# A change to a kernel

A Trainium2 kernel in raw Bass. Each change is traced through the code before it is run; then its result is given, and at the end why.

## The inputs

From the reference program:

~~~python
kernel_name = 'mk_lm_tower_d1_tok_ids256_r4_4aa2df'
~~~

The reference program's inputs, by name, type and shape:

~~~text
x: int32 [128, 128]
L0_tok_spans0: int32 [1024, 4]
L0_tok_spans1: int32 [1024, 4]
L0_tok_spans2: int32 [1024, 4]
L0_tok_emb_table: float32 [8000, 192]
L0_tok_w_down: float32 [192, 64]
L0_tok_b_down: float32 [64]
L0_tok_wc1: float32 [64, 256]
L0_tok_bc1: float32 [256]
L0_tok_wc2: float32 [256, 64]
L0_tok_bc2: float32 [64]
L0_attn_time_w: float32 [512]
L0_attn_time_mix_k: float32 [1, 1, 64]
L0_attn_time_mix_v: float32 [1, 1, 64]
L0_attn_time_mix_r: float32 [1, 1, 64]
L0_attn_Wk: float32 [64, 64]
L0_attn_Wv: float32 [64, 64]
L0_attn_Wr: float32 [64, 64]
L0_attn_Wo: float32 [64, 64]
L0_ffn_Wq_pk: float32 [64, 512]
L0_ffn_pk_keys: float32 [2, 64, 8, 32]
L0_ffn_Wq: float32 [64, 512]
L0_ffn_keys_table: float32 [32768, 64]
L0_ffn_values_table: float32 [32768, 64]
L0_ffn_Wo: float32 [512, 64]
~~~

## The kernel

This version passes the check below. Parts that the changes do not touch are left out, as marked.

~~~python
from contextlib import ExitStack
import concourse.bass as bass
from concourse import mybir
import numpy as np
F32 = mybir.dt.float32
BF16 = mybir.dt.bfloat16
I32 = mybir.dt.int32
U32 = mybir.dt.uint32
U16 = mybir.dt.uint16
ALU = mybir.AluOpType
ACT = mybir.ActivationFunctionType
AX = mybir.AxisListType
P = 128
B, T, C = 128, 128, 64
N_TOK = B * T
VOCAB, D_EMB = 8000, 192
# ... lines 17 to 19 left out
HEADS, KEYS, TOPK = 8, 64, 16
# ... lines 21 to 25 left out
BLOCK = 4
BT = BLOCK * T
DENSE, PICKED = 6, 2
UNITS = (B // BLOCK) * DENSE
CI, CJ = 16, 8
NI, NJ = KEYS // CI, KEYS // CJ
CHUNKS = NI * NJ
# ... lines 33 to 38 stand in the diff
LOAD_HALF = 16 * (NI + NJ // 2 + 1)
TABLES = 16 * (DENSE * 2 * NJ * NI + 2 * PICKED)
CODE = 32
GROUP = P // TOPK
TILES = T // GROUP
GATHERS = PICKED * TILES
LUMP = 16
GROUPS = GATHERS // LUMP
RELAY = PICKED * T
# ... lines 48 to 63 left out
def wait(eng, sem, value):
    if isinstance(value, int) and value <= 0:
        return
    eng.wait_ge(sem, value)
def tower(nc, x, spans0, spans1, spans2, emb_table, w_down, b_down, wc1, bc1, wc2, bc2,
# ... lines 69 to 71 left out
    with ctx:
        def sb(name, shape, dt):
            return ctx.enter_context(nc.sbuf_tensor(name, shape, dt))
        def pb(name):
            return ctx.enter_context(nc.psum_tensor(name, [P, 512], F32))
# ... lines 77 to 80 left out
        buf_d = dram("buf_d", (N_TOK, C), F32)
# ... lines 82 to 86 left out
        kv_d = dram("kv_d", (B // BLOCK * HEADS, P, BT), F32)
        h1_d = dram("h1_d", (B, T, C), F32)
        xn_d = dram("xn_d", (B, C, T), F32)
# ... lines 90 to 94 left out
        combo = scratch_s[:, 0:8192].bitcast(BF16).rearrange("p (c t) -> p c t", c=CHUNKS)
        picks = scratch_s[:, 8192:8192 + GATHERS * P].rearrange("p (g n d) -> p g n d", g=PICKED, n=TILES)
        table = table_s[:, :].rearrange("p (c d) -> p c d", c=CHUNKS)
# ... lines 98 to 104 left out
        emb_t = scratch_s[:, 0:4 * 4 * D_EMB].rearrange("p (k j d) -> p k j d", k=4, j=4)
        meanT = scratch_s[:, 3072:3072 + 1024]
        eT1 = scratch_s[:, 4096:4096 + 4 * P]
        eT2 = scratch_s[:, 5120:5120 + 4 * P]
        same = scratch_s[:, 6144:6144 + 1024]
# ... lines 110 to 112 left out
        hidT = scratch_s[:, 11776:11776 + 2048].rearrange("p (m n) -> p m n", m=2)
# ... lines 114 to 116 left out
        id_f = sb("id_f", [P, P], F32)
# ... lines 118 to 123 left out
        causal = sb("causal", [P, P], F32)
        sel_s = sb("sel_s", [ROWS, P], BF16)
        sel_d = sb("sel_d", [ROWS, P], BF16)
# ... lines 127 to 136 left out
        wc1_t = scratch_s[:, 14848:14848 + 256]
# ... lines 138 to 144 left out
        rowbufs = [table_s[:, 0:4096], scratch_s[:, 8192:8192 + 4096]]
# ... lines 146 to 149 left out
        wq_t = sb("wq_t", [C, HEADS * C], F32)
        wo_f = sb("wo_f", [P, HEADS, C], F32)
# ... lines 152 to 159 left out
        sp_m = sb("sp_m", [P, ROUNDS, 8, SPAN], F32)
        tg_f = sb("tg_f", [P, ROUNDS, 8], F32)
        tg_n = sb("tg_n", [P, ROUNDS, 8], F32)
# ... lines 163 to 170 stand in the diff
        stats = sb("stats", [P, 6], F32)
        mv = sb("mv", [P, 2], F32)
        rstd = sb("rstd", [P, 1], F32)
# ... lines 174 to 178 left out
        xxT = sb("xxT", [P, T], F32)
# ... lines 180 to 212 left out
        count = sb("count", [P, DENSE, TOPK], F32)
        resid = sb("resid", [P, 2, DENSE, KEYS], F32)
        vals = sb("vals", [P, 2, PICKED, TOPK], F32)
        spread = sb("spread", [P, 2 * PICKED, GROUP, TOPK], F32)
        gidx = sb("gidx", [P, 2, GATHERS], U32)
        gweight = sb("gweight", [P, 2, GATHERS, GROUP], F32)
# ... lines 219 to 240 stand in the diff
        tgt_in dup_ok buf_w src_in0 src_in1 masked summed mean_ok mean_tr mean_c hid_mm hid_ok comp_mm
        comp_ok scat_ok prep_step pk_tr pk_c pk_step pk_ok mix_ok toep_tr toep_c toep_mm toep_ok pick_c
        tab_w combo_in0 combo_in1 scores_ready test_ready exp_ready weights_ready pv_done kv_ready kv_w
        h0_in norm_step ve_ok lnv_ok guess_ok newton rstd_ok xn2_ok xn2_tr xxT_ok kvr_mm kclip_ok
        er_ok k_ok kv_ok scan_mm den_step rwkv_ok rw_tr rwT_ok proj_mm h1_ok xn_ok xn_tr xnT_ok h1_w xn_w
# ... lines 246 to 248 left out
        pair_eq pair_mul fold_step spread_ok relay_mm gidx_ok gweight_ok order_ok gmm gkv_ok gkv_w
        rows_tr rows_c rows_w c_in q_mm q_ok
# ... lines 251 to 253 left out
        S = {n: sem(n) for n in names}
# ... lines 255 to 259 left out
        def _(sp):
# ... lines 261 to 284 left out
            sp.dma_start(tw_d[0:1, :], time_w[None, TIME_LEN - T:]).then_inc(S["tw_w"], 16)
            sp.wait_ge(S["consts"], 17)
            sp.dma_start(tw_d[1:2, :], junk[0:1, 0:T]).then_inc(S["tw_w"], 16)
# ... lines 288 to 294 left out
            for r in range(ROUNDS):
                sp.dma_start(tgt_row[:, r], tgt_d[r:r + 1, :].to_broadcast([P, N_SPAN])).then_inc(
                    S["tgt_in"], 16)
            def order_tables(lo, hi):
                with sp.Fori(lo, hi) as h:
                    for kv, tab in enumerate((keys_v, vals_v)):
                        for j in range(CJ):
                            for i2 in range(NI):
                                sp.dma_start(
# ... lines 304 to 318 stand in the diff
                wait(sp, S["pv_done"], done)
                sp.dma_start(table[:, k * HALF:(k + 1) * HALF], tab_d[head, :, k * HALF:(k + 1) * HALF, :]).then_inc(
                    S[f"combo_in{k}"], 16)
                if k == 0:
                    sp.wait_ge(S["rows_w"], rows)
                for g in range(NI):
                    src = rows_d[u, g * SIDE0_ROWS:(g + 1) * SIDE0_ROWS, :]
                    dst = combo[0:SIDE0_ROWS].rearrange("p (gj gi) t -> p gj gi t", gi=NI)[
                        :, k * (NJ // 2):(k + 1) * (NJ // 2), g, :]
                    sp.dma_start(dst, src[:, None, :].to_broadcast([SIDE0_ROWS, NJ // 2, BT])).then_inc(
                        S[f"combo_in{k}"], 16)
                for g in range(k * (NJ // 2), (k + 1) * (NJ // 2)):
                    src = rows_d[u, SIDE_ROWS + g * SIDE1_ROWS:SIDE_ROWS + (g + 1) * SIDE1_ROWS, :]
                    sp.dma_start(combo[SIDE0_ROWS:ROWS, g * NI:(g + 1) * NI, :],
                                 src[:, None, :].to_broadcast([SIDE1_ROWS, NI, BT])).then_inc(
                        S[f"combo_in{k}"], 16)
            def store_unit(m, x):
                if isinstance(m, int):
                    at = 4 * m - m % 2 + x
                else:
                    at = sp.snap(4 * m - m % 2 + x)
                sp.wait_ge(S["kv_ready"], 3 * m + x + 1)
                sp.dma_start(kv_d[bass.ds(at, 1)].rearrange("a p t -> (a p) t"), kv_out[:, :]).then_inc(S["kv_w"], 16)
            def load_next(q, par, m, w, rows):
# ... lines 343 to 350 stand in the diff
                    sp.dma_start(h0[:, :], buf_d[0:T, :]).then_inc(S["h0_in"], 16)
                if Bb and not opening and par == 0:
# ... lines 353 to 366 stand in the diff
                    sp.dma_start(kv_d[bass.ds(gb, PICKED), :, bass.ds(gq, T)].rearrange(
                        "h p t -> p h t"), kv_g[:, :, :]).then_inc(S["gkv_w"], 16)
                if F:
                    sp.wait_ge(S["h1_ok"], b + 1)
                    nb = snap((b + 1) % B)
                    sp.dma_start(h0[:, :], buf_d[bass.ds(nb * T, T), :]).then_inc(S["h0_in"], 16)
                    sp.dma_start(h1_d[bass.ds(b, 1)].rearrange("a t c -> (a t) c"), h1[:, :]).then_inc(S["h1_w"], 16)
                if Bb and par == 1:
                    store_unit(m, 1)
                if Bb:
                    load_next(1, par, m, w, 16 * t if Tl else 16 * B)
                if F:
                    sp.wait_ge(S["xnT_ok"], b + 1)
                    sp.dma_start(xn_d[bass.ds(b, 1)].rearrange("a c t -> (a c) t"), xnT[:, :]).then_inc(S["xn_w"], 16)
                if Tl:
                    sp.wait_ge(S["rows_c"], ROW_GROUPS * (t + 1))
                    dst = rows_d[bass.ds(tb * DENSE, DENSE), :, bass.ds(tq * T, T)].rearrange(
                        "h (k p) t -> p (h k) t", p=P)
                    sp.dma_start(dst, rowsT.rearrange("p (k t) -> p k t", t=T)).then_inc(S["rows_w"], 16)
                if Bb and par == 0:
                    store_unit(m, 0)
                if (Bb and not last) or first:
                    if first:
# ... lines 390 to 398 stand in the diff
            sp.wait_ge(S["out_w"], 16 * B)
            sp.wait_ge(S["kv_w"], 16 * UNITS)
            sp.wait_ge(S["gkv_w"], 16 * B)
            sp.wait_ge(S["tab_w"], TABLES)
            sp.wait_ge(S["rows_w"], 16 * B)
            sp.wait_ge(S["h1_w"], 16 * B)
            sp.wait_ge(S["xn_w"], 16 * B)
        @block.gpsimd
        def _(pool):
            g = nc.gpsimd
            cs = S["consts"]
            g.memset(id_f[:, :], 0.0).then_inc(cs, 1)
# ... lines 411 to 413 left out
            g.memset(causal[:, :], 0.0).then_inc(cs, 1)
            g.memset(sel_s[:, :], 0.0).then_inc(cs, 1)
            g.memset(sel_d[:, :], 0.0).then_inc(cs, 1)
            g.memset(order_p[:, :], 0.0).then_inc(cs, 1)
            g.memset(junk[:, 0:T], 0.0).then_inc(cs, 1)
# ... lines 419 to 443 left out
            for m, s0, s1 in ((sel_s, (0, CI, 2 * CI), (SIDE0_ROWS, SIDE0_ROWS + CJ, SIDE0_ROWS + 2 * CJ)),
                              (sel_d, (3 * CI,), (SIDE0_ROWS + 3 * CJ,))):
                v = m[:, :].rearrange("r (j i) -> r j i", i=CI)
                for base, pat in [(s, [[0, CJ], [-1, CI]]) for s in s0] + [(s, [[-1, CJ], [0, CI]]) for s in s1]:
                    pool.wait_ge(cs, n)
                    g.affine_select(out=v, in_=v, pattern=pat, compare_op=ALU.not_equal, fill=1.0,
                                    base=-base, channel_multiplier=1).then_inc(cs, 1)
                    n += 1
            pool.wait_ge(S["ids_ok"], 1)
            for n in range(P // 4):
                wait(pool, S["emb_tr"], n - 3)
                for j in range(4):
                    g.indirect_dma_start(emb_t[:, n % 4, j, :], None, emb_table,
                                         bass.IndirectOffsetOnAxis(ids_u[:, 4 * n + j:4 * n + j + 1], 0)).then_inc(
                        S[f"emb_in{n % 4}"], 16)
            pool.wait_ge(S["buf_w"], 32)
            pool.wait_ge(S["span_ok"], 1)
            for r in range(ROUNDS):
# ... lines 462 to 464 left out
                for m in range(8):
                    for s in range(SPAN):
                        g.indirect_dma_start(src_t[:, m, s, :], None, buf_d,
                                             bass.IndirectOffsetOnAxis(sp_u[:, r, m, s:s + 1], 0)).then_inc(
                            S[f"src_in{m // 4}"], 16)
                pool.wait_ge(S["dup_ok"], 1)
                for hf in range(2):
                    pool.wait_ge(S[f"src_in{hf}"], 16 * 16 * (r + 1))
                for m in range(8):
                    if m % 4 == 0:
                        pool.wait_ge(S["comp_ok"], 2 * r + m // 4 + 1)
                    g.indirect_dma_start(buf_d, bass.IndirectOffsetOnAxis(tg_u[:, r, m:m + 1], 0),
# ... lines 477 to 483 stand in the diff
                for q in range(GROUPS):
                    h, first = q // (GROUPS // PICKED), q % (GROUPS // PICKED) * LUMP
                    if q:
                        hb, nb = (q * LUMP - 1) // TILES, (q * LUMP - 1) % TILES
                        pool.wait_ge(S[f"pick{hb}_in{nb // 8}"], 128 * t + 16 * (nb % 8 + 1))
                    wait(pool, S["order_ok"], GROUPS * (t - 1) + q + 1)
                    if first == 0:
                        wait(pool, S["gmm"], PICKED * (t - 1) + h + 1)
                    g.tensor_tensor(order_p[:, q:q + 1], order_p[:, GROUPS:], order_p[:, GROUPS:], ALU.add).then_inc(
                        S["order_ok"], 1)
                    for n in range(first, first + LUMP):
                        at = h * TILES + n
                        g.indirect_dma_start(picks[:, h, n, :], None, pick_d[h],
                                             bass.IndirectOffsetOnAxis(gidx[:, par, at:at + 1], 0)).then_inc(
                            S[f"pick{h}_in{n // 8}"], 16)
            run_windows(pool, window)
        @block.tensor
        def _(pe):
            mm, tr = nc.tensor.matmul, nc.tensor.transpose
            def fence(column):
                mm(column, id_b[:, :], id_b[:, 0:1], start=True, stop=True)
# ... lines 505 to 512 left out
            for n in range(2 * HEADS):
                wait(pe, S["pk_step"], n)
                k, r = n // 4, (n % 4) * D_KEY
                last = mm(PD[n // HEADS][0:C, (n % HEADS) * KEYS:(n % HEADS + 1) * KEYS],
# ... lines 517 to 519 left out
            tr(PO[:, 0:P], toep_raw, id_f[:, :]).then_inc(S["toep_tr"], 1)
            pe.wait_ge(S["toep_c"], 1)
            mm(PO[:, P:2 * P], toep_mid, flip, start=True, stop=True).then_inc(S["toep_mm"], 1)
            with pe.Fori(0, P // 16) as i:
                for k in range(4):
# ... lines 525 to 531 stand in the diff
                    pe.wait_ge(S["emb_c2"], n + 1)
                    for j in range(4):
                        mm(XA[:, j * C:(j + 1) * C], eT1[:, j * P:(j + 1) * P], wd1, start=True, stop=False)
                        last = mm(XA[:, j * C:(j + 1) * C], eT2[0:C + 1, j * P:(j + 1) * P],
                                  wd2[0:C + 1], start=False, stop=True)
                    last.then_inc(S["emb_mm"], 1)
                    pe.wait_ge(S["emb_out"], n + 1)
# ... lines 539 to 541 left out
            for n in range(2 * ROUNDS):
                hf, first = n % 2, 4 * (n % 2)
                pe.wait_ge(S["mean_ok"], n + 1)
                for m in range(4):
                    last = tr((XA, XC)[hf][0:C, m * P:(m + 1) * P], mean_t[:, first + m, :], id_f[:, :])
# ... lines 547 to 553 stand in the diff
                for m in range(first, first + 4):
                    o = XO[:, m * C:(m + 1) * C]
                    for k in range(2):
                        mm(o, hidT[:, k, m * P:(m + 1) * P], wc2_t[:, k, :], start=k == 0, stop=False)
                    last = mm(o, ones_r[0:1, :], bc2_t[0:1, :], start=False, stop=True)
                last.then_inc(S["comp_mm"], 1)
            pe.wait_ge(S["comp_ok"], 2 * ROUNDS)
            pe.wait_ge(S["pick_c"], 3)
            def unit_of(j, par, m):
                return 3 * m + (3 * par + j // HALF) // 2
# ... lines 564 to 577 stand in the diff
                    w, j, m, par = w - 1, j + PER, m - (1 - par), 1 - par
                c = place_of(j, par)
# ... lines 580 to 586 stand in the diff
                    if gather_slot(n) != (s if t is b else s + SLOTS):
                        continue
                    h, at = n // TILES, n % TILES
                    if n == 0:
                        pe.wait_ge(S["gweight_ok"], b + 1)
                        wait(pe, S["gkv_ok"], b)
                    if at % 8 == 0:
                        pe.wait_ge(S[f"pick{h}_in{at // 8}"], 128 * (b + 1))
                        fence(GO[:, n * GROUP:n * GROUP + 1])
                    ins = mm(GO[:, n * GROUP:(n + 1) * GROUP], picks[:, h, at, :], gweight[:, par, n, :],
# ... lines 597 to 599 left out
            def front(s, b):
                if s == 7:
                    pe.wait_ge(S["xn2_ok"], b + 1)
                    wait(pe, S["sim_ok"], 2 * b)
                    wait(pe, S["rows_c"], ROW_GROUPS * (b - 1))
# ... lines 605 to 634 left out
            def tail(s, t, F):
                if s == 19:
                    pe.wait_ge(S["spread_ok"], t + 1)
                    wait(pe, S["gkv_ok"], t)
# ... lines 639 to 643 left out
                if s in (40, 42, 44):
                    n = (s - 40) // 2
                    if n == 0:
                        pe.wait_ge(S["tree_step"], TREE * (t + 1))
                        pe.wait_ge(S["low_ok"], 2 * (t + 1))
                        if F:
# ... lines 650 to 652 left out
                    fence(XA[:, 0:1])
                    for j in range(8):
                        m = 8 * n + j
# ... lines 656 to 714 stand in the diff
                        front(s, t + 1)
                    if Tl:
# ... lines 717 to 728 stand in the diff
            a = nc.scalar.activation
            act.wait_ge(S["pk_tr"], 1)
            a(pkqT, PG[0][:, 0:256].rearrange("p (k c) -> p k c", k=4), ACT.Copy).then_inc(S["pk_c"], 1)
            a(keysT, PG[1][:, 0:256].rearrange("p (k c) -> p k c", k=4), ACT.Copy).then_inc(S["pk_c"], 1)
            for n in range(2):
                act.wait_ge(S["pk_step"], HEADS * (n + 1))
                a(pk_m[:, n * 512:(n + 1) * 512], PD[n][0:C, :], ACT.Copy).then_inc(S["pk_ok"], 1)
            act.wait_ge(S["toep_tr"], 1)
            a(toep_mid, PO[:, 0:P], ACT.Copy).then_inc(S["toep_c"], 1)
            act.wait_ge(S["toep_mm"], 1)
            a(toepT[:, :], PO[:, P:2 * P], ACT.Copy).then_inc(S["toep_ok"], 1)
            for hf in range(2):
                with act.Fori(0, P // 32) as i:
# ... lines 742 to 748 stand in the diff
            for n in range(2 * ROUNDS):
                hf = n % 2
                act.wait_ge(S["mean_tr"], n + 1)
# ... lines 752 to 764 stand in the diff
                a(kv_out[:, :], PO[:, :], ACT.Copy).then_inc(S["kv_ready"], 1)
            def gather_out(t):
                act.wait_ge(S["gmm"], PICKED * t)
                wait(act, S["gkv_w"], 16 * (t - 1))
                a(kv_g[:, :, :], GO[:, 0:RELAY].rearrange("p (h t) -> p h t", h=PICKED), ACT.Copy).then_inc(S["gkv_ok"], 1)
            def root(n):
                a(lnv[:, :], vareps[:, :], ACT.Ln).then_inc(S["lnv_ok"], 1)
                act.wait_ge(S["lnv_ok"], n + 1)
                a(guess[:, :], lnv[:, :], ACT.Exp, scale=-0.5).then_inc(S["guess_ok"], 1)
            def front(s, b):
# ... lines 775 to 777 left out
                if s == 8:
                    act.wait_ge(S["xn2_tr"], b + 1)
                    a(xxT[0:C, :], XA[0:C, 0:P], ACT.Copy).then_inc(S["xxT_ok"], 1)
                    a(xxT[C:P, 1:T], XA[C:P, 0:T - 1], ACT.Copy).then_inc(S["xxT_ok"], 1)
# ... lines 782 to 806 left out
            def tail(s, t):
# ... lines 808 to 810 left out
                if s == 13:
# ... lines 812 to 814 left out
                    a(zinv[:, :], lnz0[:, :], ACT.Exp, scale=-1.0).then_inc(S["zinv_ok"], 1)
                if s in (19, 24):
                    if s == 19:
                        act.wait_ge(S["shifted_ok"], 2 * (t + 1))
                        wait(act, S["rows_tr"], ROW_GROUPS * t)
# ... lines 820 to 822 left out
                    for side, pt in enumerate((parts0, parts1)):
                        a(pt[:, :, :, part, :], resid[:, side].rearrange("p h (g i) -> p h g i", i=(CI, CJ)[side]),
                          ACT.Copy).then_inc(S[("high_ok", "mid_ok")[part]], 1)
                if s in (41, 43, 45):
                    n = (s - 41) // 2
                    act.wait_ge(S["rows_tr"], ROW_GROUPS * t + n + 1)
                    if n == 0:
# ... lines 830 to 869 stand in the diff
                    if F:
                        front(s, t + 1)
# ... lines 872 to 878 stand in the diff
        @block.vector
        def _(dve):
# ... lines 881 to 883 left out
            def fence(chain):
                v.tensor_copy(fence_t[:, chain:chain + 1], fence_t[:, 3:4])
# ... lines 886 to 939 left out
            for n in range(2 * ROUNDS):
                r, hf = n // 2, n % 2
                g = slice(4 * hf, 4 * hf + 4)
                src, mean = src_t[:, g], mean_t[:, g]
                dve.wait_ge(S[f"src_in{hf}"], 16 * 16 * (r + 1))
                v.tensor_tensor(src, src, sp_m[:, r, g, :, None].to_broadcast([P, 4, SPAN, C]),
                                ALU.mult).then_inc(S["masked"], 1)
                dve.wait_ge(S["masked"], n + 1)
                v.tensor_tensor(src[:, :, 0:2], src[:, :, 0:2], src[:, :, 2:4], ALU.add).then_inc(S["summed"], 1)
                dve.wait_ge(S["summed"], 2 * n + 1)
                v.tensor_tensor(mean, src[:, :, 0], src[:, :, 1], ALU.add).then_inc(S["summed"], 1)
                dve.wait_ge(S["summed"], 2 * n + 2)
                v.tensor_tensor(mean, mean, n_in[:, r, g, None].to_broadcast([P, 4, C]), ALU.mult).then_inc(
                    S["mean_ok"], 1)
                dve.wait_ge(S["comp_mm"], n + 1)
                wait(dve, S["scat_ok"], 128 * r)
                v.tensor_copy(comp_t[:, g], XO[:, hf * 256:(hf + 1) * 256].rearrange(
                    "p (g d) -> p g d", g=4)).then_inc(S["comp_ok"], 1)
            dve.wait_ge(S["pick_c"], 3)
# ... lines 959 to 966 stand in the diff
                    dve.wait_ge(S["guess_ok"], n + 1)
                    v.tensor_scalar(newt[:, 0:1], vareps[:, :], guess[:, :], guess[:, :], ALU.mult,
                                    ALU.mult).then_inc(S["newton"], 1)
                if k == 1:
                    dve.wait_ge(S["newton"], 2 * n + 1)
                    v.tensor_scalar(newt[:, 1:2], newt[:, 0:1], -0.5, 1.5, ALU.mult, ALU.add).then_inc(
                        S["newton"], 1)
                if k == 2:
                    dve.wait_ge(S["newton"], 2 * n + 2)
                    v.tensor_scalar(rstd[:, :], newt[:, 1:2], guess[:, :], None, ALU.mult).then_inc(S["rstd_ok"], 1)
# ... lines 977 to 1124 left out
            def tail(s, t, par):
# ... lines 1126 to 1237 left out
                if s == 37:
                    dve.wait_ge(S["tree_step"], TREE * t + 9)
                    wait(dve, S["rows_tr"], ROW_GROUPS * t)
                    for side, pt in enumerate((parts0, parts1)):
# ... lines 1242 to 1244 left out
                if s == 21:
                    dve.wait_ge(S["relay_mm"], t + 1)
                    wait(dve, S["gmm"], PICKED * (t - 1))
                    v.tensor_copy(gidx[:, par, :], GO[:, RELAY:RELAY + GATHERS]).then_inc(S["gidx_ok"], 1)
                    v.tensor_tensor(gweight[:, par], GO[:, RELAY + GATHERS:RELAY + 2 * GATHERS, None].to_broadcast(
# ... lines 1250 to 1279 stand in the diff
                    if Bb and j is not None:
                        chunk_mask(j, w)
                    if F:
                        front(s, t + 1)
# ... lines 1284 to 1311 stand in the diff
        "L0_attn_Wr", "L0_attn_Wo", "L0_ffn_Wq_pk", "L0_ffn_pk_keys", "L0_ffn_Wq", "L0_ffn_keys_table",
        "L0_ffn_values_table", "L0_ffn_Wo"]
def kernel(**inputs):
# ... lines 1315 to 1320 left out
    out = nc.dram_tensor("out_h", (B, T, C), F32, kind="ExternalOutput").ap()
# ... lines 1322 to 1324 left out
~~~

## The check

Each version is built for the chip and then run in the instruction-level simulator with its race detector on. The run must end, and the outputs must be finite and agree with the reference within bounds. A version can fail by a data race, a semaphore race, a deadlock, NaN or inf, wrong values, a read of memory that it has not written, or a refusal by the build. The simulator fills memory that was never written with NaN and refuses most reads of bytes that still belong to an earlier tile.

## Change 1, to the kernel above

~~~diff
--- before.py
+++ after.py
@@ -33,6 +33,10 @@
 SLOTS = 2 * CHUNKS
 HALF = CHUNKS // 2
 PER = CHUNKS * DENSE // BLOCK
+PSN, LOOK, PDN, LAG = 2, 2, 2, 2
+ED, WD = 4, 6
+ATT_GROUPS = 4
+ATT_SLOTS = (8, 21, 34, 47)
 SIDE0_ROWS, SIDE1_ROWS = 4 * CI, 4 * CJ
 ROWS = SIDE0_ROWS + SIDE1_ROWS
 SIDE_ROWS = 4 * KEYS
@@ -163,8 +167,8 @@
         tg_u = sb("tg_u", [P, ROUNDS, 8], U32)
         dup = sb("dup", [P, ROUNDS, 8], F32)
         n_in = sb("n_in", [P, ROUNDS, 8], F32)
-        E = sb("E", [P, 2, BT], F32)
-        W = sb("W", [P, 4, BT], F32)
+        E = sb("E", [P, ED, BT], F32)
+        W = sb("W", [P, WD, BT], F32)
         kv_out = sb("kv_out", [P, BT], F32)
         kv_g = sb("kv_g", [P, PICKED, T], F32)
         h0 = sb("h0", [P, C], F32)
@@ -219,22 +223,22 @@
         kv_c = sb("kv_c", [P, HEADS, T], F32)
         xnT_c = sb("xnT_c", [C, T], F32)
         h1_c = sb("h1_c", [P, C], F32)
-        qT = sb("qT", [C, 4, T], F32)
-        att = sb("att", [P, 4, T], F32)
-        attT = sb("attT", [P, 4, T], F32)
-        vo = sb("vo", [P, 4, C], F32)
-        nmax = sb("nmax", [P, 4], F32)
-        asum = sb("asum", [P, 4], F32)
-        rsum = sb("rsum", [P, 4], F32)
+        qT = sb("qT", [C, HEADS, T], F32)
+        att = sb("att", [P, 2, T], F32)
+        attT = sb("attT", [P, 2, T], F32)
+        vo = sb("vo", [P, 2, C], F32)
+        nmax = sb("nmax", [P, 2], F32)
+        asum = sb("asum", [P, 2], F32)
+        rsum = sb("rsum", [P, 2], F32)
         res = sb("res", [P, C], F32)
-        PS = pb("ps_s")
-        PD = [pb("ps_d0"), pb("ps_d1")]
+        banks = [pb(f"ps_{n}") for n in range(PSN + PDN)]
+        PS, PD = banks[:PSN], banks[PSN:]
         PO = pb("ps_o")
         XA = pb("ps_a")
         XC = pb("ps_c")
-        XO = pb("ps_x")
         GO = pb("ps_g")
-        PG = [PS, GO]
+        PG, PH = [PS[0], GO], PD
+        XO = PO
         XAb = XA[:, :].bitcast(BF16)
         names = """loads_w loads_p loads_q loads_x loads_sp emb_in0 emb_in1 emb_in2 emb_in3 emb_tr
         emb_c1 emb_c2 emb_mm emb_out consts ids_ok sp_ok span_ok tw_w tw_in tgt_w
@@ -304,15 +308,15 @@
                                     tab_d[h, j * CI:(j + 1) * CI].rearrange(
                                         "i (g i2) d -> i g i2 d", i2=NI)[:, :, i2, kv * C:(kv + 1) * C],
                                     tab[h, j, :, :, i2, :]).then_inc(S["tab_w"], 16)
+            for hf in range(2):
+                sp.wait_ge(S["emb_out"], (P // 8) * (hf + 1))
+                sp.dma_start(buf_d.rearrange("(p j) d -> p (j d)", p=P)[:, hf * 4096:(hf + 1) * 4096],
+                             rowbufs[hf]).then_inc(S["buf_w"], 16)
             for g in range(PICKED):
                 for kv, tab in enumerate((keys_table, values_table)):
                     sp.dma_start(pick_d[g][:, kv * C:(kv + 1) * C],
                                  tab[(DENSE + g) * NUM_KV:(DENSE + g + 1) * NUM_KV, :]).then_inc(S["tab_w"], 16)
             order_tables(0, DENSE)
-            for hf in range(2):
-                sp.wait_ge(S["emb_out"], (P // 8) * (hf + 1))
-                sp.dma_start(buf_d.rearrange("(p j) d -> p (j d)", p=P)[:, hf * 4096:(hf + 1) * 4096],
-                             rowbufs[hf]).then_inc(S["buf_w"], 16)
             def snap(value):
                 return value if isinstance(value, int) else sp.snap(value)
             def load_half(u, head, k, done, rows):
@@ -343,8 +347,8 @@
                 x, k = (3 * par + 1 + q) // 2, (par + 1 + q) % 2
                 pair, x = (m + 1, 0) if x == 3 else (m, x)
                 load_half(snap(3 * pair + x), snap(pair % 2 * 3 + x), k, PER * w + HALF * q, rows)
-            def window(t, par, m, F, Tl, Gp, Bb, Cc, first=False, opening=False, last=False):
-                b, w, c = t + 1, t - 4, t - 8
+            def window(t, par, m, F, Tl, Gp, Bb, Ld, Cc, first=False, opening=False, last=False):
+                b, w, c = t + 1, t - 4, t - 9
                 tb, tq = snap(t // BLOCK), snap(t % BLOCK)
                 if F and isinstance(b, int) and b == 0:
                     sp.wait_ge(S["scat_ok"], ROUNDS * 8 * 16)
@@ -353,14 +357,6 @@
                     store_unit(m - 1, 2)
                 if Bb:
                     load_next(0, par, m, w, 16 * t if Tl else 16 * B)
-                if Cc:
-                    for stored in ("h1_w", "xn_w", "gkv_w"):
-                        sp.wait_ge(S[stored], 16 * (c + 1))
-                    sp.dma_start(h1_c[:, :], h1_d[bass.ds(c, 1)].rearrange("a t c -> (a t) c")).then_inc(S["c_in"], 16)
-                    sp.dma_start(xnT_c[:, :], xn_d[bass.ds(c, 1)].rearrange("a c t -> (a c) t")).then_inc(S["c_in"], 16)
-                    sp.wait_ge(S["kv_w"], 48 * m if Bb else 16 * UNITS)
-                    sp.dma_start(kv_c[:, :, :], kv_d[bass.ds((tb - 2) * HEADS, HEADS), :, bass.ds(tq * T, T)].rearrange(
-                        "h p t -> p h t")).then_inc(S["c_in"], 16)
                 if Gp:
                     gb, gq = snap((t - 1) // BLOCK * HEADS + DENSE), snap((t - 1) % BLOCK * T)
                     sp.wait_ge(S["gkv_ok"], t)
@@ -390,9 +386,22 @@
                         sp.wait_ge(S["tab_w"], TABLES)
                         sp.wait_ge(S["pk_ok"], 2)
                     load_next(2, par, m, w, 16 * t + 16 if Tl else 16 * B)
+                if Ld:
+                    at, full = snap(t - 8), snap(16 * (t - 7))
+                    if Cc:
+                        groups = snap(ATT_GROUPS * (t - 8))
+                        sp.wait_ge(S["vo_mm"], groups)
+                    for stored in ("h1_w", "xn_w", "gkv_w"):
+                        sp.wait_ge(S[stored], full)
+                    sp.dma_start(xnT_c[:, :], xn_d[bass.ds(at, 1)].rearrange("a c t -> (a c) t")).then_inc(S["c_in"], 16)
+                    sp.wait_ge(S["kv_w"], 48 * m if Bb else 16 * UNITS)
+                    sp.dma_start(kv_c[:, :, :], kv_d[bass.ds((tb - 2) * HEADS, HEADS), :, bass.ds(tq * T, T)].rearrange(
+                        "h p t -> p h t")).then_inc(S["c_in"], 16)
                 if Cc:
-                    sp.wait_ge(S["res_ok"], 2 * c + 2)
+                    sp.wait_ge(S["res_ok"], c + 1)
                     sp.dma_start(out[bass.ds(c, 1)].rearrange("a t c -> (a t) c"), res[:, :]).then_inc(S["out_w"], 16)
+                if Ld:
+                    sp.dma_start(h1_c[:, :], h1_d[bass.ds(at, 1)].rearrange("a t c -> (a t) c")).then_inc(S["c_in"], 16)
                 if last:
                     store_unit(m, 2)
             run_windows(sp, window)
@@ -477,7 +486,7 @@
                                          comp_t[:, m, :], None, bounds_check=N_TOK - 1,
                                          oob_is_err=False).then_inc(S["scat_ok"], 16)
             pool.wait_ge(S["tab_w"], TABLES)
-            def window(t, par, m, F, Tl, Gp, Bb, Cc, first=False, opening=False, last=False):
+            def window(t, par, m, F, Tl, Gp, Bb, Ld, Cc, first=False, opening=False, last=False):
                 if not Tl:
                     return
                 pool.wait_ge(S["gidx_ok"], t + 1)
@@ -525,7 +534,7 @@
                     n = 4 * i + k
                     pe.wait_ge(S[f"emb_in{k}"], 64 * (i + 1))
                     for j in range(4):
-                        tr(PS[:, j * P:(j + 1) * P], emb_t[:, k, j, 0:P], id_f[:, :])
+                        tr(PS[0][:, j * P:(j + 1) * P], emb_t[:, k, j, 0:P], id_f[:, :])
                         last = tr(PD[0][0:C, j * P:(j + 1) * P], emb_t[:, k, j, P:D_EMB], id_f[:, :])
                     last.then_inc(S["emb_tr"], 1)
                     pe.wait_ge(S["emb_c1"], n + 1)
@@ -547,7 +556,7 @@
                 last.then_inc(S["mean_tr"], 1)
                 pe.wait_ge(S["mean_c"], n + 1)
                 for m in range(2):
-                    mm((PG, PD)[m][hf][:, :], wc1_t[0:C + 1, m * P:(m + 1) * P],
+                    mm((PG, PH)[m][hf][:, :], wc1_t[0:C + 1, m * P:(m + 1) * P],
                        meanT[0:C + 1, hf * 512:(hf + 1) * 512], start=True, stop=True).then_inc(S["hid_mm"], 1)
                 pe.wait_ge(S["hid_ok"], 2 * (n + 1))
                 wait(pe, S["comp_ok"], n)
@@ -564,14 +573,17 @@
             def place_of(j, par):
                 return (par + j // HALF) % 2 * HALF + j % HALF
             def chunk_scores(j, w, par, m):
+                if j >= PER:
+                    w, j, m, par = w + 1, j - PER, m + par, 1 - par
                 c = place_of(j, par)
                 if j % HALF == 0:
                     pe.wait_ge(S[f"combo_in{c // HALF}"], LOAD_HALF * (unit_of(j, par, m) + 1))
-                wait(pe, S["exp_ready"], PER * w + j)
-                mm(PS[:, :], sel_s[:, :], combo[0:ROWS, c, :], start=True, stop=True).then_inc(S["scores_ready"], 1)
+                wait(pe, S["exp_ready"], PER * w + j - PSN + 1)
+                mm(PS[j % PSN][:, :], sel_s[:, :], combo[0:ROWS, c, :], start=True, stop=True).then_inc(
+                    S["scores_ready"], 1)
             def chunk_test(j, w, par):
-                wait(pe, S["weights_ready"], PER * w + j - 1)
-                mm(PD[j % 2][:, :], sel_d[:, :], combo[0:ROWS, place_of(j, par), :], start=True, stop=True).then_inc(
+                wait(pe, S["weights_ready"], PER * w + j - PDN + 1)
+                mm(PD[j % PDN][:, :], sel_d[:, :], combo[0:ROWS, place_of(j, par), :], start=True, stop=True).then_inc(
                     S["test_ready"], 1)
             def chunk_sum(j, w, par, m):
                 if j < 0:
@@ -580,7 +592,7 @@
                 if c == 0:
                     wait(pe, S["kv_ready"], unit_of(j, par, m))
                 pe.wait_ge(S["weights_ready"], PER * w + j + 1)
-                mm(PO[:, :], table[:, c, :], W[:, j % 4, :], start=c == 0, stop=c == CHUNKS - 1).then_inc(
+                mm(PO[:, :], table[:, c, :], W[:, j % WD, :], start=c == 0, stop=c == CHUNKS - 1).then_inc(
                     S["pv_done"], 1)
             def gathered(s, t, b, par):
                 for n in range(GATHERS):
@@ -656,59 +668,60 @@
                         last = tr(XAb[:, j * P:(j + 1) * P], parts[:, m * P:(m + 1) * P], id_b[:, :])
                     last.then_inc(S["rows_tr"], 1)
             def attend(s, c):
-                for hg, base in ((0, 12), (1, 30)):
-                    n = 2 * c + hg
+                for q, at in ((0, 1), (1, 5)):
+                    if s == at:
+                        if q == 0:
+                            pe.wait_ge(S["c_in"], 48 * (c + 1))
+                            wait(pe, S["res_ok"], c)
+                        else:
+                            pe.wait_ge(S["q_ok"], 2 * c + 1)
+                        fence(XC[:, 0:1])
+                        for h in range(4):
+                            last = mm(XC[0:C, h * T:(h + 1) * T], wq_t[:, (4 * q + h) * C:(4 * q + h + 1) * C],
+                                      xnT_c[:, :], start=True, stop=True)
+                        last.then_inc(S["q_mm"], 1)
+                for hg, base in enumerate(ATT_SLOTS):
+                    n = ATT_GROUPS * c + hg
                     if s == base:
                         if hg == 0:
-                            pe.wait_ge(S["c_in"], 48 * (c + 1))
-                        wait(pe, S["attT_ok"], n)
+                            pe.wait_ge(S["q_ok"], 2 * c + 2)
+                        else:
+                            pe.wait_ge(S["attT_ok"], n)
                         fence(XC[:, 0:1])
-                        for h in range(4):
-                            last = mm(XC[0:C, h * T:(h + 1) * T], wq_t[:, (4 * hg + h) * C:(4 * hg + h + 1) * C],
-                                      xnT_c[:, :], start=True, stop=True)
-                        last.then_inc(S["q_mm"], 1)
-                    if s == base + 2:
-                        pe.wait_ge(S["q_ok"], n + 1)
-                        wait(pe, S["vo_ok"], n)
-                        wait(pe, S["res_ok"], n)
+                        for h in range(2):
+                            last = mm(XC[:, h * T:(h + 1) * T], qT[:, 2 * hg + h, :], kv_c[0:C, 2 * hg + h, :],
+                                      start=True, stop=True)
+                        for h in range(2):
+                            last = mm(XC[:, 256 + h * C:256 + (h + 1) * C], kv_c[C:P, 2 * hg + h, :],
+                                      wo_f[C:P, 2 * hg + h, :], start=True, stop=True)
+                        last.then_inc(S["vo_mm"], 1)
+                    if s == base + 10:
+                        pe.wait_ge(S["att_ok"], 2 * (n + 1))
+                        pe.wait_ge(S["vo_ok"], n + 1)
                         fence(XC[:, 0:1])
-                        for h in range(4):
-                            last = mm(XC[:, h * T:(h + 1) * T], qT[:, h, :], kv_c[0:C, 4 * hg + h, :],
-                                      start=True, stop=True)
-                        last.then_inc(S["att_mm"], 1)
-                        for h in range(4):
-                            last = mm(XO[:, h * C:(h + 1) * C], kv_c[C:P, 4 * hg + h, :], wo_f[C:P, 4 * hg + h, :],
-                                      start=True, stop=True)
-                        last.then_inc(S["vo_mm"], 1)
-                    if s == base + 13:
-                        pe.wait_ge(S["att_ok"], 4 * (n + 1))
-                        fence(XC[:, 0:1])
-                        for h in range(4):
+                        for h in range(2):
                             last = tr(XC[:, h * T:(h + 1) * T], att[:, h, :], id_f[:, :])
                         last.then_inc(S["att_tr"], 1)
-                    if s == base + 16:
+                    if s == base + 12:
                         pe.wait_ge(S["attT_ok"], n + 1)
-                        pe.wait_ge(S["vo_ok"], n + 1)
-                        fence(XO[:, 0:1])
-                        for h in range(4):
-                            last = mm(XO[:, 256:256 + C], attT[:, h, :], vo[:, h, :],
-                                      start=h == 0, stop=h == 3)
+                        fence(XC[:, 0:1])
+                        for h in range(2):
+                            last = mm(XC[:, 384:384 + C], attT[:, h, :], vo[:, h, :],
+                                      start=hg == 0 and h == 0, stop=hg == ATT_GROUPS - 1 and h == 1)
                         last.then_inc(S["o_mm"], 1)
-            def window(t, par, m, F, Tl, Gp, Bb, Cc, first=False, opening=False, last=False):
+            def window(t, par, m, F, Tl, Gp, Bb, Ld, Cc, first=False, opening=False, last=False):
                 w = t - 4
                 for s in range(SLOTS):
                     j = chunk_of(s)
                     if Bb and j is not None:
-                        c = place_of(j, par)
                         chunk_test(j, w, par)
-                        if c == 3:
-                            chunk_sum(j - 3, w, par, m)
-                        if c != 2 and (j > 1 or not opening):
-                            chunk_sum(j - 2, w, par, m)
-                        if j < PER - 1:
-                            chunk_scores(j + 1, w, par, m)
-                        elif not last:
-                            chunk_scores(0, w + 1, 1 - par, m + par)
+                        c = (place_of(j, par) - LAG) % CHUNKS
+                        if c == 1:
+                            chunk_sum(j - LAG - 1, w, par, m)
+                        if c != 0 and (j >= LAG or not opening):
+                            chunk_sum(j - LAG, w, par, m)
+                        if not last or j + LOOK < PER:
+                            chunk_scores(j + LOOK, w, par, m)
                     if Gp:
                         gathered(s, t, t - 1, 1 - par)
                     if F:
@@ -717,12 +730,13 @@
                         tail(s, t, F)
                         gathered(s, t, t, par)
                     if Cc:
-                        attend(s, t - 8)
+                        attend(s, t - 9)
                 if first:
-                    chunk_scores(0, w + 1, 1 - par, m + par)
+                    for j in range(LOOK):
+                        chunk_scores(PER + j, w, par, m)
                 if last:
-                    chunk_sum(PER - 2, w, par, m)
-                    chunk_sum(PER - 1, w, par, m)
+                    for j in range(PER - LAG, PER):
+                        chunk_sum(j, w, par, m)
             run_windows(pe, window)
         @block.scalar
         def _(act):
@@ -742,7 +756,7 @@
                     for k in range(4):
                         n = 4 * i + k
                         act.wait_ge(S["emb_tr"], n + P // 8 * hf + 1)
-                        a(eT1, PS[:, :], ACT.Copy).then_inc(S["emb_c1"], 1)
+                        a(eT1, PS[0][:, :], ACT.Copy).then_inc(S["emb_c1"], 1)
                         act.wait_ge(S["emb_mm"], n + P // 8 * hf + 1)
                         a(rowbufs[hf][:, bass.ds(n * 4 * C, 4 * C)], XA[:, 0:4 * C], ACT.Copy).then_inc(
                             S["emb_out"], 1)
@@ -752,13 +766,15 @@
                 a(meanT[0:C, hf * 512:(hf + 1) * 512], (XA, XC)[hf][0:C, :], ACT.Copy).then_inc(S["mean_c"], 1)
                 for m in range(2):
                     act.wait_ge(S["hid_mm"], 2 * n + m + 1)
-                    a(hidT[:, m, hf * 512:(hf + 1) * 512], (PG, PD)[m][hf][:, :], ACT.Gelu_apprx_tanh).then_inc(
+                    a(hidT[:, m, hf * 512:(hf + 1) * 512], (PG, PH)[m][hf][:, :], ACT.Gelu_apprx_tanh).then_inc(
                         S["hid_ok"], 1)
             nc.scalar.preload_act_table_set("natural_log_exp_and_others")
             def chunk_exp(j, w):
+                if j >= PER:
+                    w, j = w + 1, j - PER
                 act.wait_ge(S["scores_ready"], PER * w + j + 1)
-                wait(act, S["weights_ready"], PER * w + j - 1)
-                a(E[:, j % 2, :], PS[:, :], ACT.Exp).then_inc(S["exp_ready"], 1)
+                wait(act, S["weights_ready"], PER * w + j - ED + 1)
+                a(E[:, j % ED, :], PS[j % PSN][:, :], ACT.Exp).then_inc(S["exp_ready"], 1)
             def unit_out(u):
                 act.wait_ge(S["pv_done"], CHUNKS * (u + 1))
                 wait(act, S["kv_w"], 16 * u)
@@ -830,40 +846,43 @@
                         wait(act, S["rows_w"], 16 * t)
                     a(rowsT[:, n * 1024:(n + 1) * 1024], XAb[:, :], ACT.Copy).then_inc(S["rows_c"], 1)
             def attend(s, c):
-                for hg, base in ((0, 12), (1, 30)):
-                    n = 2 * c + hg
-                    if s == base + 1:
-                        act.wait_ge(S["q_mm"], n + 1)
-                        a(qT[:, :, :], XC[0:C, :].rearrange("p (h t) -> p h t", h=4), ACT.Copy).then_inc(S["q_ok"], 1)
-                    if s == base + 3:
-                        act.wait_ge(S["vo_mm"], n + 1)
+                for q, at in ((0, 3), (1, 7)):
+                    if s == at:
+                        act.wait_ge(S["q_mm"], 2 * c + q + 1)
+                        a(qT[:, 4 * q:4 * q + 4, :], XC[0:C, :].rearrange("p (h t) -> p h t", h=4), ACT.Copy).then_inc(
+                            S["q_ok"], 1)
+                for hg, base in enumerate(ATT_SLOTS):
+                    n = ATT_GROUPS * c + hg
+                    if s == base + 4:
+                        act.wait_ge(S["masked_ok"], n + 1)
                         wait(act, S["o_mm"], n)
-                        a(vo[:, :, :], XO[:, 0:256].rearrange("p (h d) -> p h d", h=4), ACT.Copy).then_inc(
+                        a(vo[:, :, :], XC[:, 256:384].rearrange("p (h d) -> p h d", h=2), ACT.Copy).then_inc(
                             S["vo_ok"], 1)
-                    if s in (base + 6, base + 7):
+                    if s == base + 5:
                         act.wait_ge(S["nmax_ok"], n + 1)
-                        for h in range(2 * (s - base - 6), 2 * (s - base - 6) + 2):
+                        for h in range(2):
                             a(att[:, h, :], att[:, h, :], ACT.Exp, bias=nmax[:, h:h + 1],
                               accum_out=asum[:, h:h + 1]).then_inc(S["aexp_ok"], 1)
-                    if s in (base + 10, base + 11):
+                    if s == base + 8:
                         act.wait_ge(S["rsum_ok"], n + 1)
-                        for h in range(2 * (s - base - 10), 2 * (s - base - 10) + 2):
+                        for h in range(2):
                             a(att[:, h, :], att[:, h, :], ACT.Copy, scale=rsum[:, h:h + 1]).then_inc(S["att_ok"], 1)
-                    if s == base + 14:
+                    if s == base + 11:
                         act.wait_ge(S["att_tr"], n + 1)
-                        a(attT[:, :, :], XC[:, :].rearrange("p (h t) -> p h t", h=4), ACT.Copy).then_inc(
+                        a(attT[:, :, :], XC[:, 0:256].rearrange("p (h t) -> p h t", h=2), ACT.Copy).then_inc(
                             S["attT_ok"], 1)
-            def window(t, par, m, F, Tl, Gp, Bb, Cc, first=False, opening=False, last=False):
+            def window(t, par, m, F, Tl, Gp, Bb, Ld, Cc, first=False, opening=False, last=False):
                 w = t - 4
                 for s in range(SLOTS):
                     j = chunk_of(s)
                     if Bb and j is not None:
-                        chunk_exp(j, w)
-                        if par == 0 and j == 1 and not opening:
+                        if not last or j + LOOK <= PER:
+                            chunk_exp(j + LOOK - 1, w)
+                        if par == 0 and j == LAG and not opening:
                             unit_out(3 * m - 1)
-                        if par == 0 and j == CHUNKS + 1:
+                        if par == 0 and j == CHUNKS + LAG:
                             unit_out(3 * m)
-                        if par == 1 and j == HALF + 1:
+                        if par == 1 and j == HALF + LAG:
                             unit_out(3 * m + 1)
                     if Gp and s == 14:
                         gather_out(t)
@@ -872,7 +891,10 @@
                     if Tl:
                         tail(s, t)
                     if Cc:
-                        attend(s, t - 8)
+                        attend(s, t - 9)
+                if first:
+                    for j in range(LOOK - 1):
+                        chunk_exp(PER + j, w)
                 if last:
                     unit_out(3 * m + 2)
             run_windows(act, window)
@@ -959,8 +981,8 @@
             def chunk_mask(j, w):
                 dve.wait_ge(S["exp_ready"], PER * w + j + 1)
                 dve.wait_ge(S["test_ready"], PER * w + j + 1)
-                wait(dve, S["pv_done"], PER * w + j - 3)
-                v.scalar_tensor_tensor(W[:, j % 4, :], PD[j % 2][:, :], float(TOPK), E[:, j % 2, :],
+                wait(dve, S["pv_done"], PER * w + j - WD + 1)
+                v.scalar_tensor_tensor(W[:, j % WD, :], PD[j % PDN][:, :], float(TOPK), E[:, j % ED, :],
                                        op0=ALU.is_lt, op1=ALU.mult).then_inc(S["weights_ready"], 1)
             def newton(k, n):
                 if k == 0:
@@ -1250,30 +1272,27 @@
                         [P, GATHERS, GROUP]), pick_p[:, None, :].to_broadcast([P, GATHERS, GROUP]),
                                     ALU.mult).then_inc(S["gweight_ok"], 1)
             def attend(s, c):
-                for hg, base in ((0, 12), (1, 30)):
-                    n = 2 * c + hg
+                for hg, base in enumerate(ATT_SLOTS):
+                    n = ATT_GROUPS * c + hg
+                    if s == base + 2:
+                        dve.wait_ge(S["vo_mm"], n + 1)
+                        wait(dve, S["att_tr"], n)
+                        v.scalar_tensor_tensor(att[:, :, :], XC[:, 0:256].rearrange("p (h t) -> p h t", h=2), C ** -0.5,
+                                               causal[:, None, :].to_broadcast([P, 2, T]), op0=ALU.mult,
+                                               op1=ALU.add).then_inc(S["masked_ok"], 1)
                     if s == base + 3:
-                        dve.wait_ge(S["att_mm"], n + 1)
-                        wait(dve, S["att_tr"], n)
-                        v.scalar_tensor_tensor(att[:, :, :], XC[:, :].rearrange("p (h t) -> p h t", h=4), C ** -0.5,
-                                               causal[:, None, :].to_broadcast([P, 4, T]), op0=ALU.mult,
-                                               op1=ALU.add).then_inc(S["masked_ok"], 1)
-                    if s == base + 4:
                         dve.wait_ge(S["masked_ok"], n + 1)
                         v.tensor_reduce(nmax[:, :], att[:, :, :], AX.X, ALU.max, negate=True).then_inc(
                             S["nmax_ok"], 1)
-                    if s == base + 9:
-                        dve.wait_ge(S["aexp_ok"], 4 * (n + 1))
+                    if s == base + 7:
+                        dve.wait_ge(S["aexp_ok"], 2 * (n + 1))
                         v.reciprocal(rsum[:, :], asum[:, :]).then_inc(S["rsum_ok"], 1)
-                    if s == base + 17:
-                        dve.wait_ge(S["o_mm"], n + 1)
-                        if hg == 0:
-                            wait(dve, S["out_w"], 16 * c)
-                        else:
-                            dve.wait_ge(S["res_ok"], n)
-                        v.tensor_tensor(res[:, :], (h1_c, res)[hg][:, :], XO[:, 256:256 + C], ALU.add).then_inc(
-                            S["res_ok"], 1)
-            def window(t, par, m, F, Tl, Gp, Bb, Cc, first=False, opening=False, last=False):
+                if s == 62:
+                    dve.wait_ge(S["o_mm"], ATT_GROUPS * (c + 1))
+                    dve.wait_ge(S["c_in"], 48 * (c + 1))
+                    wait(dve, S["out_w"], 16 * c)
+                    v.tensor_tensor(res[:, :], h1_c[:, :], XC[:, 384:384 + C], ALU.add).then_inc(S["res_ok"], 1)
+            def window(t, par, m, F, Tl, Gp, Bb, Ld, Cc, first=False, opening=False, last=False):
                 w = t - 4
                 for s in range(SLOTS):
                     j = chunk_of(s)
@@ -1284,28 +1303,29 @@
                     if Tl:
                         tail(s, t, par)
                     if Cc:
-                        attend(s, t - 8)
+                        attend(s, t - 9)
             run_windows(dve, window)
 def run_windows(eng, window):
-    window(-1, 1, -3, True, False, False, False, False)
-    window(0, 0, -2, True, True, False, False, False)
+    window(-1, 1, -3, True, False, False, False, False, False)
+    window(0, 0, -2, True, True, False, False, False, False)
     for t in (1, 2):
-        window(t, t % 2, (t - 4) // 2, True, True, True, False, False)
-    window(3, 1, -1, True, True, True, False, False, first=True)
-    window(4, 0, 0, True, True, True, True, False, opening=True)
+        window(t, t % 2, (t - 4) // 2, True, True, True, False, False, False)
+    window(3, 1, -1, True, True, True, False, False, False, first=True)
+    window(4, 0, 0, True, True, True, True, False, False, opening=True)
     for t in (5, 6, 7):
-        window(t, t % 2, (t - 4) // 2, True, True, True, True, False)
-    window(8, 0, 2, True, True, True, True, True)
+        window(t, t % 2, (t - 4) // 2, True, True, True, True, False, False)
+    window(8, 0, 2, True, True, True, True, True, False)
     with eng.Fori(4, B // 2 - 1) as i:
-        window(2 * i + 1, 1, i - 2, True, True, True, True, True)
-        window(2 * i + 2, 0, i - 1, True, True, True, True, True)
-    window(B - 1, 1, B // 2 - 3, False, True, True, True, True)
-    window(B, 0, B // 2 - 2, False, False, True, True, True)
-    window(B + 1, 1, B // 2 - 2, False, False, False, True, True)
-    window(B + 2, 0, B // 2 - 1, False, False, False, True, True)
-    window(B + 3, 1, B // 2 - 1, False, False, False, True, True, last=True)
+        window(2 * i + 1, 1, i - 2, True, True, True, True, True, True)
+        window(2 * i + 2, 0, i - 1, True, True, True, True, True, True)
+    window(B - 1, 1, B // 2 - 3, False, True, True, True, True, True)
+    window(B, 0, B // 2 - 2, False, False, True, True, True, True)
+    window(B + 1, 1, B // 2 - 2, False, False, False, True, True, True)
+    window(B + 2, 0, B // 2 - 1, False, False, False, True, True, True)
+    window(B + 3, 1, B // 2 - 1, False, False, False, True, True, True, last=True)
     with eng.Fori(B + 4, B + 8) as t:
-        window(t, 0, 0, False, False, False, False, True)
+        window(t, 0, 0, False, False, False, False, True, True)
+    window(B + 8, 0, 0, False, False, False, False, False, True)
 _INS = ["x", "L0_tok_spans0", "L0_tok_spans1", "L0_tok_spans2", "L0_tok_emb_table", "L0_tok_w_down",
         "L0_tok_b_down", "L0_tok_wc1", "L0_tok_bc1", "L0_tok_wc2", "L0_tok_bc2", "L0_attn_time_w",
         "L0_attn_time_mix_k", "L0_attn_time_mix_v", "L0_attn_time_mix_r", "L0_attn_Wk", "L0_attn_Wv",
~~~

### Trace

1. Hunks in order.
 - Constants: PSN, LOOK, PDN and LAG are 2; ED=4, WD=6; ATT_GROUPS=4, ATT_SLOTS=(8,21,34,47).
 - SBUF: E has 4 slots, W 6; qT holds 8 heads; att, attT, vo, nmax, asum and rsum hold 2.
 - PSUM: PS becomes two banks, PD two, XO becomes an alias of PO, PH=PD.
 - SP: the buf_w stores move ahead of the table copies; the c_in loads move late in the window under Ld, with attention at t-9.
 - Pool: signature only.
 - PE: PS[0] in the embedding part, PH in the compressor, two-chunk lookahead, attend rewritten entirely in XC.
 - ACT: exp one slot ahead, unit_out at LAG, attend by pairs of heads.
 - DVE: W slots modulo 6, attend by pairs, one residual add at s=62.
 - run_windows: the Ld argument and one more trailing window.

2. PSUM space and aliases. Banks: 4 in `banks`, plus PO, XA, XC, GO, making 8 of 8. XO=PO is used by the compressor (`comp_mm`), and PE waits `comp_ok` at 2*ROUNDS before its windows write PO, so the DVE reads are finished. The toeplitz use of PO comes earlier, but its ACT read `a(toepT...)` precedes ACT's `emb_c1` and thus the embedding work PE waits for. The alias closes there.

3. SBUF growth. E adds 4096 bytes, W 4096, qT 2048; att and attT drop 1024 each, vo 512. Net is about 7.5 KiB per partition. The total cannot be formed because most allocations are left out.

4. Moved stores. Does SP waiting on `emb_out` before the table copies block anything? emb_out needs the pool gathers, PE, ACT and DVE; the printed PE and ACT lines before it use pk, toep and emb semaphores, none of them tab_w. Pool waits `buf_w` 32 and only later `tab_w`. No cycle is visible.

5. Chunk pipeline, first trips. PER=48, HALF=16. In window t=3 (w=-1), PE issues chunk_scores(48) and (49), which map to w=0, j=0 and 1, m=0, par=0. Their `exp_ready` waits are on values -1 and 0, skipped. ACT issues chunk_exp(48), hence E slot 0. Window t=4, j=0: the test goes to PD[0]; scores(2) waits exp_ready >= 1 before reusing PS[0]; ACT performs exp(1); DVE masks chunk 0. At j=2, c=(2-2)%32=0 and nothing is summed. At j=3, c=1, so sum(0) and sum(1) run. Each has weights_ready satisfied by earlier masks.

6. Middle and last trips. At j=34, place 2, c=0, the sum is skipped; at j=35 sums 32 and 33 run, the first waiting on kv_ready for the unit. ACT's unit_out(3m) stands at j=34, where pv_done must be 32: sums 30 and 31 are issued at j=32 and 33. Good. For par=1 the boundary is j=16, and unit_out is at j=18. In the last window scores stop at 47, exp at 47 (`j + LOOK <= PER`), and the final sums are 46 and 47. Reuse of E waits weights_ready up to j-3, W waits pv_done up to j-5, PD waits weights_ready up to j-1. The rings are covered.

7. SP ordering. load_next(2) waits pv_done 48w+32, reached before PE needs scores(48) at j=46. The new wait `vo_mm >= 4*(t-8)` belongs to c=t-9, whose last group is at s=47 in the same window and depends only on data already loaded. The `res_ok` wait comes after it and is met by s=62. The next h1_c load follows `res_ok`, so h1_c is not overwritten under its reader. Only xnT_c and kv_c are loaded earlier, both after the last vo_mm; MATMULs complete in program order, so the q reads are finished too. No cycle.

8. Load counts. t=8 has Ld without Cc and makes c_in 48. In t=9, c=0, PE waits 48. Window B+7 loads element 127; window B+8 has c=127. `kv_w` 48*m at t=8 is 96, six units, which is block 0. This closes.

9. Attention within XC. Group 0: scores go to columns 0:256, vo to 256:384. DVE reads the scores after `vo_mm`; ACT reads vo only after `masked_ok`, so those two engines do not meet in the bank. PE's transpose waits att_ok and vo_ok; ACT copies attT; PE's output matmul waits attT_ok. The next group's fence waits attT_ok too. At s=62 DVE waits o_mm 4*(c+1), and the next window's q matmul waits res_ok. Bank accesses by the printed attend code are ordered. Whether front or tail also use XC is in left-out lines.

10. What survives in columns 384:448 across four groups? At base+12 the line is `mm(XC[:, 384:384 + C], ..., start=hg == 0 and h == 0, stop=...)`. For hg=0, h=0 clears and overwrites, h=1 adds: the columns hold heads 0 and 1. Then at s=21 comes `fence(XC[:, 0:1])`, with start=True over all 128 partitions, and score and vo matmuls with `start=True, stop=True` in the same bank. The Trainium skill's PSUM page says a first_mm matmul clears the written bits over the entire 2 KiB bank in every quadrant it writes, not merely over its own columns. The bits of 384:448 are therefore clear while its data remains.

11. Does anything set them again before hg=1 accumulates? The vo writes cover 256:384, the transposes 0:256, and the fence just before the output matmul clears again. At s=33, hg=1, h=0 has start=False and finds clear bits: it overwrites with head 2. h=1 finds them set and adds head 3. Heads 0 and 1 are gone. The same happens at s=46 and at s=59. At s=62 the columns contain heads 6 and 7 only.

12. Is this rescued elsewhere? `res = h1_c + XC[:, 384:448]` is now a single add; the earlier version added each group's result into res separately. Its four-head accumulation in XO had no intervening start=True in that bank. Nothing stores the partial sums of groups 0 to 2. Every batch element's output loses six of eight heads' contribution, finite but wrong.

13. Weighing. The chunk rings, semaphore counts and load order close on the printed lines. Remaining uncertainty is in unseen front/tail uses of PS or XC and the SBUF total. The fault in steps 10 and 11 needs no particular schedule, since PE order fixes it. The forecast is a run to the end with finite outputs that disagree with the reference.

Verdict before the run: it gives wrong values (chance of passing: 6 in 100).

### Result

The version failed with a data race.

~~~text
PsumBankConflict: PSUM bank conflict (core 0): PE WRITE(ps_c) and the earlier PE WRITE(ps_c) both use PSUM bank 6, partitions 0-31, and nothing orders them: the earlier instruction is PE instruction #2161 and engine PE is only synchronized with PE instructions through #2148. PSUM collision: two Tensor Engine matmuls from different row tiles (stationary operands at SBUF partitions 0 and 64, tiling mode 64x128) write the same PSUM bank quadrant (partitions 0-127 and 0-127) without ordering. The PE array runs different row tiles of one tiling mode concurrently; on trn2 this is NRT error 1004 (PSUM_COLLISION) at 4 or more fp32 columns per matmul and silently wrong sums at 1-2 columns.
Prior Instruction I-6596 :  PE Matmult out=[dt.float32@ps_c_set+128:[[512, 128], [1, 128]]] in=[dt.float32@kv_c_set+128:[[1024, 64], [1, 128]], dt.float32@qT_set+128:[[1024, 64], [1, 128]]] start_tensor_calc=True stop_tensor_calc=True tile_size=(64, 128) tile_position=(0, 0) 
Current Instruction I-6597 :  PE Matmult out=[dt.float32@ps_c_set+256:[[512, 128], [1, 64]]] in=[dt.float32@wo_f_set+32768:[[512, 64], [1, 64]], dt.float32@kv_c_set+65536:[[1024, 64], [1, 128]]] start_tensor_calc=True stop_tensor_calc=True tile_size=(64, 128) tile_position=(64, 0) 
~~~

## Trying a fix

The message names two PE matmuls on `ps_c`, bank 6. I-6596 is a score matmul at columns 128:256, from row tile 0; I-6597 is the first value matmul at 256:320, from partitions 64 to 127. PE is synchronized with itself only through #2148; the earlier write is #2161. The change moved the value products from `XO` into `XC` and dropped the increment between the loops. Row tiles run concurrently, so queue order does not separate them. The repair puts a completion wait there: `att_mm`, which the earlier version incremented at that place. No other printed `attend` bank mixes row tiles. The wait does nothing for steps 10 to 12: later starts still clear the bits of columns 384:448, so in this repair each group's sum is also added to `res` before the bank is reused.

~~~diff
--- before.py
+++ after.py
@@ -399,5 +399,5 @@
                         "h p t -> p h t")).then_inc(S["c_in"], 16)
                 if Cc:
-                    sp.wait_ge(S["res_ok"], c + 1)
+                    sp.wait_ge(S["res_ok"], ATT_GROUPS * c + ATT_GROUPS)
                     sp.dma_start(out[bass.ds(c, 1)].rearrange("a t c -> (a t) c"), res[:, :]).then_inc(S["out_w"], 16)
                 if Ld:
@@ -673,5 +673,5 @@
                         if q == 0:
                             pe.wait_ge(S["c_in"], 48 * (c + 1))
-                            wait(pe, S["res_ok"], c)
+                            wait(pe, S["res_ok"], ATT_GROUPS * c)
                         else:
                             pe.wait_ge(S["q_ok"], 2 * c + 1)
@@ -687,9 +687,11 @@
                             pe.wait_ge(S["q_ok"], 2 * c + 2)
                         else:
-                            pe.wait_ge(S["attT_ok"], n)
+                            pe.wait_ge(S["res_ok"], n)
                         fence(XC[:, 0:1])
                         for h in range(2):
                             last = mm(XC[:, h * T:(h + 1) * T], qT[:, 2 * hg + h, :], kv_c[0:C, 2 * hg + h, :],
                                       start=True, stop=True)
+                        last.then_inc(S["att_mm"], 1)
+                        pe.wait_ge(S["att_mm"], n + 1)
                         for h in range(2):
                             last = mm(XC[:, 256 + h * C:256 + (h + 1) * C], kv_c[C:P, 2 * hg + h, :],
@@ -708,5 +710,5 @@
                         for h in range(2):
                             last = mm(XC[:, 384:384 + C], attT[:, h, :], vo[:, h, :],
-                                      start=hg == 0 and h == 0, stop=hg == ATT_GROUPS - 1 and h == 1)
+                                      start=h == 0, stop=h == 1)
                         last.then_inc(S["o_mm"], 1)
             def window(t, par, m, F, Tl, Gp, Bb, Ld, Cc, first=False, opening=False, last=False):
@@ -1288,9 +1290,13 @@
                         dve.wait_ge(S["aexp_ok"], 2 * (n + 1))
                         v.reciprocal(rsum[:, :], asum[:, :]).then_inc(S["rsum_ok"], 1)
-                if s == 62:
-                    dve.wait_ge(S["o_mm"], ATT_GROUPS * (c + 1))
-                    dve.wait_ge(S["c_in"], 48 * (c + 1))
-                    wait(dve, S["out_w"], 16 * c)
-                    v.tensor_tensor(res[:, :], h1_c[:, :], XC[:, 384:384 + C], ALU.add).then_inc(S["res_ok"], 1)
+                    if s == base + 12:
+                        dve.wait_ge(S["o_mm"], n + 1)
+                        if hg == 0:
+                            dve.wait_ge(S["c_in"], 48 * (c + 1))
+                            wait(dve, S["out_w"], 16 * c)
+                        else:
+                            dve.wait_ge(S["res_ok"], n)
+                        v.tensor_tensor(res[:, :], (h1_c if hg == 0 else res)[:, :], XC[:, 384:384 + C],
+                                        ALU.add).then_inc(S["res_ok"], 1)
             def window(t, par, m, F, Tl, Gp, Bb, Ld, Cc, first=False, opening=False, last=False):
                 w = t - 4
~~~

The `att_mm` wait orders the two row tiles, and four additions keep all eight heads. `res_ok` now rises by four per element, which the SP and PE waits follow; each next group waits for the DVE read, so the bank is free. No space is added. The new risks are a PE wait on DVE at every group, which could close a cycle with left-out front or tail lines, and a second hidden fault such as an unseen use of `XO`. Both look modest. Chance of passing: 77 in 100.

The patched version passed the check.

The pass confirms the joint patch, which was not run on a chip. The wait on `att_mm` cures the race, and by the `has_written` rule the four adds cure the lost sums; no run tested either part alone. Given up are score and value matmuls overlapping, the single add, and starting a group before DVE's read. For the sums alone, one unbroken chain at the end over stored `attT` and `vo` of all heads would also do, at the price of more SBUF; the score and value matmuls into `XC` would still need a wait or an explicit drain between them.

## Why change 1 failed

The deciding rule is in the message and in the Trainium skill's PSUM page: two TensorE writes from different row tiles of one mode into one bank and quadrant collide, and queue order does not separate them. Disjoint columns do not help. Before the change the two products went to two banks. A chip is harmed too: the page measured error 1004 at 4 or more fp32 columns, and these writes have 128 and 64.

The sums of steps 10 to 12 fall under the page's other rule: a start clears the bits of its whole bank in the quadrants it writes, so a chain may have no other start in that bank and those quadrants before it ends.

The trace in hindsight. Step 9 went wrong: "Bank accesses by the printed attend code are ordered." It compared PE with ACT and DVE and took PE against itself as ordered. The diff shows `kv_c[0:C, ...]` followed by `kv_c[C:P, ...]` into the same `XC` with no wait between. The removed code sent its four `vo` matmuls to `XO[:, h * C:(h + 1) * C]`. Step 2 listed the bank aliases but did not ask which row tiles now share `XC`. Step 7's "MATMULs complete in program order" holds for the use made of it there, but that order does not keep two row tiles from writing one bank at the same time.

Steps 10 to 12 name a second fault, cleared `has_written` bits between groups. By the PSUM page it is real, but no run showed it: the race came first, and the patched version ends each group's chain at its second head and adds the sum to `res`. Step 13's forecast of a run to the end was false.

To carry over. When a change moves matmuls into a shared PSUM bank, compare the start partitions of the operands of neighbouring matmuls. Matmuls from different row tiles of one tiling mode, here half-height operands at 0 and at 64, that write one bank in a common quadrant need a wait on the first one's completion or an explicit drain between them, even on one engine and in disjoint columns; different banks also avoid the collision.
